# A change to a kernel

A Trainium2 kernel in Tile for eight cores. Each change is traced through the code before it is run; then its result is given, and at the end why.

## The inputs

From the reference program:

~~~python
kernel_name = 'mk_cond_seq_d1_seqx_r2_5cddd0'
~~~

The reference program's inputs, by name, type and shape, before any split over the cores:

~~~text
x: bfloat16 [64, 128, 512]
cond_1024: bfloat16 [64, 512]
L0_cond_norm1_w: bfloat16 [512]
L0_cond_film1_w: bfloat16 [512, 1024]
L0_cond_film1_b: bfloat16 [1024]
L0_cond_q_w: bfloat16 [512, 512]
L0_cond_q_b: bfloat16 [512]
L0_cond_k_w: bfloat16 [512, 512]
L0_cond_k_b: bfloat16 [512]
L0_cond_v_w: bfloat16 [512, 512]
L0_cond_v_b: bfloat16 [512]
L0_cond_proj_w: bfloat16 [512, 512]
L0_cond_proj_b: bfloat16 [512]
L0_cond_norm2_w: bfloat16 [512]
L0_cond_film2_w: bfloat16 [512, 1024]
L0_cond_film2_b: bfloat16 [1024]
L0_cond_mlp_w1: bfloat16 [512, 2048]
L0_cond_mlp_b1: bfloat16 [2048]
L0_cond_mlp_w2: bfloat16 [2048, 512]
L0_cond_mlp_b2: bfloat16 [512]
~~~

## The kernel

This version passes the check below.

~~~python
from concourse import bass, mybir
from concourse.libnrt import (
    PhysicalAddress,
    get_dma_mask_from_physical,
    logical_to_physical_core_id,
)
from concourse.masks import make_identity
P = 128
D = 512
H = 2048
NB = 8
RANKS = [list(range(8))]
BF = mybir.dt.bfloat16
F32 = mybir.dt.float32
ALU = mybir.AluOpType
ACTF = mybir.ActivationFunctionType
AX = mybir.AxisListType
ENG = mybir.EngineType
ALL = ("core_a", "core_b", "hbm")
L = "L0_cond_"
EPS = 1e-6
SCALE = D ** -0.5
def input_shard_spec():
    return {
        "x": (ALL, None, None),
        L + "film1_w": (None, ALL),
        L + "film2_w": (None, ALL),
        L + "k_w": (ALL, None),
        L + "proj_w": (None, ALL),
    }
def route_to_rank0(arm):
    lg = arm.logical
    root = logical_to_physical_core_id(lg - lg % 8, arm.node_id_4 & 1, trn_type="TRN2")
    pa = PhysicalAddress.from_phys(root)
    mask = 0 if lg % 8 == 0 else get_dma_mask_from_physical(arm.pa.phys, root)
    return lg % 8, pa, mask
def kernel(tc, ins, outs):
    nc = tc.nc
    out = outs[0]
    w = {k[len(L):]: v for k, v in ins.items() if k.startswith(L)}
    x_in, cond_in = ins["x"], ins["cond_1024"]
    def after(ins_, dep):
        tc.add_manual_dep(
            ins_.ins, dep.ins.name,
            mybir.DependencyInfo(mybir.DependencyClass.Sync, mybir.DependencyReason.DATA),
            reason="order of loads")
    with (
        tc.tile_pool(name="const", bufs=1) as cp,
        tc.tile_pool(name="work", bufs=2) as wp,
        tc.tile_pool(name="mm", bufs=4, space=bass.MemoryType.PSUM) as pm,
        tc.tile_pool(name="tp", bufs=2, space=bass.MemoryType.PSUM) as pt,
        tc.tile_pool(name="sc", bufs=2, space=bass.MemoryType.PSUM) as psc,
        tc.manual_schedule(),
    ):
        wk = cp.tile([64, D], BF, name="wk")
        wq = cp.tile([P, 4, D], BF, name="wq", tag="ta")
        cond = cp.tile([64, D], BF, name="cond")
        fw = cp.tile([P, 2, 4, P], BF, name="fw")
        xa = [cp.tile([P, 4, D], BF, name="x%d" % h) for h in range(2)]
        wv = cp.tile([P, 4, D], BF, name="wv", tag="tb")
        wpj = cp.tile([P, 4, 64], BF, name="wpj")
        qv = w["q_w"][:, :].rearrange("(t p) d -> p t d", p=P)
        xv = x_in[:, :, :].rearrange("b p d -> p b d")
        wvv = w["v_w"][:, :].rearrange("(t p) d -> p t d", p=P)
        nc.scalar.dma_start(out=wq[:, 0:2], in_=qv[:, 0:2])
        nc.sync.dma_start(out=wk[:], in_=w["k_w"][:, :])
        nc.scalar.dma_start(out=wq[:, 2:4], in_=qv[:, 2:4])
        nc.sync.dma_start(out=cond[:], in_=cond_in[:, :])
        nc.sync.dma_start(out=fw[:, 0], in_=w["film1_w"][:, :].rearrange("(t p) f -> p t f", p=P))
        nc.sync.dma_start(out=xa[0][:, 0:2], in_=xv[:, 0:2])
        nc.sync.dma_start(out=xa[0][:, 2:4], in_=xv[:, 2:4])
        nc.sync.dma_start(out=wpj[:], in_=w["proj_w"][:, :].rearrange("(t p) d -> p t d", p=P))
        nc.sync.dma_start(out=wv[:], in_=wvv)
        def rows_tile(names, nm):
            n = sum(w[k].shape[0] // P for k in names)
            t = cp.tile([n, P], BF, name=nm)
            r = 0
            for k in names:
                m = w[k].shape[0] // P
                nc.gpsimd.dma_start(out=t[r:r + m, :], in_=w[k][:].rearrange("(k p) -> k p", p=P))
                at[k] = r
                r += m
            return t, n
        at = {}
        zeros = cp.tile([P, D], BF, name="zeros")
        nc.vector.memset(zeros[:], 0.0)
        one = cp.tile([1, 1], BF, name="one")
        nc.vector.memset(one[:], 1.0)
        ident = cp.tile([P, P], BF, name="ident")
        make_identity(nc, ident[:])
        vecq, nq = rows_tile(("q_b", "v_b"), "vecq")
        veca, na = rows_tile(("film1_b", "norm1_w"), "veca")
        mhalf = cp.tile([P, 8], F32, name="mhalf")
        nc.vector.memset(mhalf[:], -0.5)
        fr = [cp.tile([P, 8, 8], F32, name="fr%d" % k) for k in range(2)]
        prod = [cp.tile([P, 5, 8, 64], BF, name="prod%d" % k) for k in range(2)]
        def turned(src, nm):
            tps = pt.tile([P, 4, 64], BF, name="tps")
            for t in range(4):
                nc.tensor.transpose(tps[:, t], src[:, t * P:(t + 1) * P], ident[:64, :64])
            c = cp.tile([P, 4, 64], BF, name=nm)
            nc.vector.tensor_copy(c[:], tps[:])
            return c
        def film_shard(k):
            ps = psc.tile([P, 64], F32, name="fps", tag="sps")
            for t in range(4):
                nc.tensor.matmul(ps[:], fw[:, k, t], condT[:, t], start=t == 0, stop=t == 3)
            fl = cp.tile([P, 64], F32, name="fl%d" % k)
            nc.vector.tensor_copy(fl[:], ps[:])
            return fl
        def columns(src, n, nm, dt):
            ps = pt.tile([P, 64], BF, name="tps")
            nc.tensor.transpose(ps[:, :n], src[:], ident[:n, :n])
            c = cp.tile([P, n], dt, name=nm)
            nc.vector.tensor_copy(c[:], ps[:, :n])
            return c
        def turn_block(src, lt, it, eng, pool, tag):
            tps = pool.tile([P, 4, P], BF, name="tw", tag=tag)
            for dt in range(4):
                nc.tensor.transpose(tps[:, dt], src[:, it, dt * P:(dt + 1) * P], ident[:])
            o = lt[:, :, it * P:(it + 1) * P]
            if eng:
                nc.scalar.copy(o, tps[:])
            else:
                nc.vector.tensor_copy(o, tps[:])
        def weight_product(lt, rhs, bias):
            ps = psc.tile([P, 5, 64], F32, name="wps", tag="sps")
            for it in range(4):
                for dt in range(4):
                    nc.tensor.matmul(ps[:, it], lt[:, dt, it * P:(it + 1) * P], rhs[:, dt], start=dt == 0, stop=dt == 3)
            for dt in range(4):
                nc.tensor.matmul(ps[:, 4], bias[:, dt:dt + 1].to_broadcast([P, P]), rhs[:, dt], start=dt == 0, stop=dt == 3)
            return ps
        scl, shf = [None, None], [None, None]
        def film_cols(k, c):
            fb, nw = at["film%d_b" % (k + 1)], at["norm%d_w" % (k + 1)]
            f = cp.tile([P, 8, 8], F32, name="film%d" % k)
            nc.vector.tensor_tensor(f[:], fr[k][:], c[:, fb:fb + 8].unsqueeze(2).to_broadcast([P, 8, 8]), op=ALU.add)
            s = cp.tile([P, 4, 8], F32, name="scl%d" % k)
            nc.vector.scalar_tensor_tensor(s[:], f[:, 0:4], 1.0, c[:, nw:nw + 4].unsqueeze(2).to_broadcast([P, 4, 8]), op0=ALU.add, op1=ALU.mult)
            scl[k], shf[k] = s, f[:, 4:8, :]
        def square_sum(src, acc, dve):
            junk = wp.tile([P, D], BF, name="junk%d" % dve)
            if dve:
                return nc.vector.scalar_tensor_tensor(junk[:], src, 1.0 / D, src, op0=ALU.mult, op1=ALU.mult, accum_out=acc)
            else:
                nc.scalar.activation(junk[:], src, ACTF.Square, scale=float(D ** -0.5), accum_out=acc)
        def rstd_of(ss, n, nm):
            v = cp.tile([P, n], F32, name=nm + "v")
            nc.gpsimd.tensor_scalar(v[:], ss, 1.0, EPS, op0=ALU.mult, op1=ALU.add)
            r = cp.tile([P, n], F32, name=nm)
            nc.gpsimd.tensor_tensor(r[:], v[:], mhalf[:, :n], op=ALU.pow)
            return r
        def scaled(src, rstd):
            xn = wp.tile([P, D], BF, name="xn", bufs=4)
            nc.vector.tensor_scalar(xn[:], src, rstd, None, op0=ALU.mult)
            return xn
        def turn_tokens(xn, pool, tag):
            ps = pool.tile([P, 4, P], BF, name="tps", tag=tag)
            for t in range(4):
                nc.tensor.transpose(ps[:, t], xn[:, t * P:(t + 1) * P], ident[:])
            return ps
        def normed_T(xn, k, b, hT, c, act=False):
            film_out(turn_tokens(xn, pt, "tps"), k, b, hT, c, act)
        def film_out(ps, k, b, hT, c, act=False):
            for t in range(4):
                o = hT[:, t, c * P:(c + 1) * P]
                if act:
                    nc.scalar.activation(o, ps[:, t], ACTF.Identity, scale=scl[k][:, t, b:b + 1], bias=shf[k][:, t, b:b + 1])
                else:
                    nc.vector.tensor_scalar(o, ps[:, t], scl[k][:, t, b:b + 1], shf[k][:, t, b:b + 1], op0=ALU.mult, op1=ALU.add)
        hT = [cp.tile([P, 4, D], BF, name="hT%d" % h, tag="h%d" % h) for h in range(2)]
        ss = [cp.tile([P, 4], F32, name="ss%d" % h) for h in range(2)]
        with tc.collective(replica_groups=RANKS, shared_outs=[fr[0][:], fr[1][:], prod[0][:], prod[1][:]], sems=4, stream="exchange") as cc:
            def film_send(k, fl):
                inc = cc.remote_dma_broadcast_einops(fr[k][:], fl[:], remote_sem=cc.sems[k], rearrange="R p (S b) -> S p R b")
                cc.wait_inc(cc.sems[k], inc, acquire=[fr[k][:]])
            def prod_send(k, s):
                inc = cc.remote_dma_broadcast_einops(prod[k][:], s[:], remote_sem=cc.sems[2 + k], repeat="R p t j -> S p t R j")
                cc.wait_inc(cc.sems[2 + k], inc, acquire=[prod[k][:]])
                return cc.last_trigger
            def busy(n):
                ps = pm.tile([P, D], F32, name="mm")
                for _ in range(n):
                    nc.tensor.matmul(ps[:], zeros[:, :P], zeros[:], start=True, stop=True)
            busy(6)
            wqT = cp.tile([P, 4, D], BF, name="wqT", tag="tc")
            turn_block(wq, wqT, 0, 0, pm, "mm")
            turn_block(wq, wqT, 1, 1, pm, "mm")
            wkT = turned(wk, "wkT")
            turn_block(wq, wqT, 2, 0, pm, "mm")
            turn_block(wq, wqT, 3, 1, pm, "mm")
            condT = turned(cond, "condT")
            colsq = columns(vecq, nq, "colsq", BF)
            film_send(0, film_shard(0))
            ps = weight_product(wqT, wkT, colsq[:, 0:4])
            square_sum(xa[0][:, 0], ss[0][:, 0:1], 0)
            square_sum(xa[0][:, 1], ss[0][:, 1:2], 1)
            rs = [rstd_of(ss[0][:, 0:2], 2, "rs00")]
            sa = cp.tile([P, 5, 64], BF, name="sa")
            made_a = nc.scalar.copy(sa[:], ps[:])
            sent_a = prod_send(0, sa)
            for h in (0, 2):
                after(nc.sync.dma_start(out=xa[1][:, h:h + 2], in_=xv[:, 4 + h:6 + h]), made_a)
            after(nc.sync.dma_start(out=fw[:, 1], in_=w["film2_w"][:, :].rearrange("(t p) f -> p t f", p=P)), made_a)
            square_sum(xa[0][:, 2], ss[0][:, 2:3], 1)
            square_sum(xa[0][:, 3], ss[0][:, 3:4], 0)
            rs.append(rstd_of(ss[0][:, 2:4], 2, "rs02"))
            busy(3)
            colsa = columns(veca, na, "colsa", F32)
            busy(2)
            wvT = cp.tile([P, 4, D], BF, name="wvT", tag="td")
            xn = [scaled(xa[0][:, i], rs[0][:, i:i + 1]) for i in range(2)]
            film_cols(0, colsa)
            normed_T(xn[0], 0, 0, hT[0], 0, True)
            turned1 = turn_tokens(xn[1], pt, "tps")
            turn_block(wv, wvT, 0, 0, pm, "mm")
            xn = [scaled(xa[0][:, i], rs[1][:, i - 2:i - 1]) for i in range(2, 4)]
            film_out(turned1, 0, 1, hT[0], 1)
            turn_block(wv, wvT, 1, 1, pm, "mm")
            late = [turn_tokens(xn[i], psc, "sps") for i in range(2)]
            turn_block(wv, wvT, 2, 0, pm, "mm")
            film_out(late[0], 0, 2, hT[0], 2)
            film_out(late[1], 0, 3, hT[0], 3, True)
            turn_block(wv, wvT, 3, 1, pm, "mm")
            bps = pt.tile([P, 4], F32, name="bps", tag="tps")
            for t in range(4):
                nc.tensor.matmul(bps[:, t:t + 1], prod[0][0:1, 4, 2 * t:2 * t + 2, :].rearrange("p r j -> p (r j)"), one[:], start=True, stop=True)
            bcol = cp.tile([P, 4], F32, name="bcol")
            nc.vector.tensor_copy(bcol[:], bps[:])
            gT = [cp.tile([P, 4, D], BF, name="gT%d" % h, tag="ta" if h == 0 else "tc") for h in range(2)]
            def g_tile(hf, jt):
                ps = pm.tile([P, D], F32, name="mm")
                for it in range(4):
                    nc.tensor.matmul(ps[:], prod[0][:, it, 2 * jt:2 * jt + 2, :].rearrange("p r j -> p (r j)"), hT[hf][:, it], start=it == 0, stop=it == 3)
                nc.scalar.activation(gT[hf][:, jt], ps[:], ACTF.Identity, bias=bcol[:, jt:jt + 1])
            gp = [pm.tile([P, D], F32, name="mm") for jt in range(4)]
            def g0_part(lo, jt):
                for it in range(4):
                    nc.tensor.matmul(gp[jt][:, lo:lo + 256], prod[0][:, it, 2 * jt:2 * jt + 2, :].rearrange("p r j -> p (r j)"), hT[0][:, it, lo:lo + 256], start=it == 0, stop=it == 3)
                if lo:
                    nc.scalar.activation(gT[0][:, jt], gp[jt][:], ACTF.Identity, bias=bcol[:, jt:jt + 1])
            for jt in range(4):
                g0_part(0, jt)
            square_sum(xa[1][:, 0], ss[1][:, 0:1], 0)
            square_sum(xa[1][:, 1], ss[1][:, 1:2], 0)
            ps = weight_product(wvT, wpj, colsq[:, 4:8])
            sv = cp.tile([P, 5, 64], BF, name="sv")
            nc.vector.tensor_copy(sv[:], ps[:])
            sent_v = prod_send(1, sv)
            square_sum(xa[1][:, 2], ss[1][:, 2:3], 1)
            square_sum(xa[1][:, 3], ss[1][:, 3:4], 1)
            vecb, nb = rows_tile(("film2_b", "norm2_w", "mlp_b1"), "vecb")
            rs = [rstd_of(ss[1][:, j:j + 2], 2, "rs1%d" % j) for j in (0, 2)]
            pb = cp.tile([P, D], BF, name="pb")
            nc.gpsimd.dma_start(out=pb[:], in_=w["proj_b"][:].partition_broadcast(P))
            b2 = cp.tile([P, D], BF, name="b2")
            nc.gpsimd.dma_start(out=b2[:], in_=w["mlp_b2"][:].partition_broadcast(P))
            for jt in range(4):
                g0_part(256, jt)
            film_send(1, film_shard(1))
        w1 = cp.tile([P, 4, H], BF, name="w1")
        for t in range(4):
            after(nc.sync.dma_start(out=w1[:, t], in_=w["mlp_w1"][t * P:(t + 1) * P, :]), sent_v)
        w2 = cp.tile([P, 16, D], BF, name="w2")
        for q in range(4):
            after(nc.sync.dma_start(out=w2[:, 4 * q:4 * q + 4], in_=w["mlp_w2"][512 * q:512 * q + 512, :].rearrange("(t p) d -> p t d", p=P)), sent_v)
        def scores(hf):
            sp = psc.tile([P, 4, P], F32, name="sps", tag="sps")
            for i in range(4):
                for jt in range(4):
                    nc.tensor.matmul(sp[:, i], gT[hf][:, jt, i * P:(i + 1) * P], hT[hf][:, jt, i * P:(i + 1) * P], start=jt == 0, stop=jt == 3)
            mx = wp.tile([P, 4], F32, name="mx")
            nc.vector.reduce_max(mx[:], sp[:], axis=AX.X)
            nmx = wp.tile([P, 4], F32, name="nmx")
            nc.vector.tensor_scalar(nmx[:], mx[:], -SCALE, None, op0=ALU.mult)
            e = wp.tile([P, 4, P], BF, name="e")
            sm = wp.tile([P, 4], F32, name="sm")
            for i in range(4):
                nc.scalar.activation(e[:, i], sp[:, i], ACTF.Exp, bias=nmx[:, i:i + 1], scale=SCALE, accum_out=sm[:, i:i + 1])
            return e, sm
        v = [cp.tile([P, 4, D], BF, name="v%d" % h, tag="tb" if h == 0 else "td") for h in range(2)]
        def values(hf, i):
            ps = pm.tile([P, D], F32, name="mm")
            for it in range(4):
                nc.tensor.matmul(ps[:], hT[hf][:, it, i * P:(i + 1) * P], prod[1][:, it].rearrange("p r j -> p (r j)"), start=it == 0, stop=it == 3)
            nc.scalar.copy(v[hf][:, i], ps[:])
        xb = [cp.tile([P, 4, D], BF, name="xb%d" % h) for h in range(2)]
        def residual(hf):
            for i in range(4):
                nc.gpsimd.tensor_tensor(xb[hf][:, i], xa[hf][:, i], bvp[:].rearrange("p r j -> p (r j)"), op=ALU.add)
        x2 = [cp.tile([P, 4, D], BF, name="x2_%d" % h) for h in range(2)]
        h2T = [None, None]
        ss2 = [cp.tile([P, 4], F32, name="ss2%d" % h) for h in range(2)]
        def attend(hf, e, sm):
            ri = wp.tile([P, 4], F32, name="ri")
            nc.vector.reciprocal(ri[:], sm[:])
            eps = pt.tile([P, 4, P], BF, name="tps")
            for i in range(4):
                nc.tensor.transpose(eps[:, i], e[:, i], ident[:])
            eT = wp.tile([P, 4, P], BF, name="eT")
            nc.vector.tensor_copy(eT[:], eps[:])
            return eT, ri
        def weigh(hf, eT, ri, i):
            ps = pm.tile([P, D], F32, name="mm")
            nc.tensor.matmul(ps[:], eT[:, i], v[hf][:, i], start=True, stop=True)
            nc.vector.scalar_tensor_tensor(x2[hf][:, i], ps[:], ri[:, i:i + 1], xb[hf][:, i], op0=ALU.mult, op1=ALU.add)
        def residual2(hf):
            for i in range(4):
                nc.gpsimd.tensor_tensor(xb[hf][:, i], x2[hf][:, i], b2[:], op=ALU.add)
        g = [cp.tile([P, 16, D], BF, name="gl%d" % hf) for hf in range(2)]
        c1 = at["mlp_b1"]
        def mlp1(hf, hts):
            for ht in hts:
                ps = pm.tile([P, D], F32, name="mm")
                for t in range(4):
                    nc.tensor.matmul(ps[:], w1[:, t, ht * P:(ht + 1) * P], h2T[hf][:, t], start=t == 0, stop=t == 3)
                nc.scalar.activation(g[hf][:, ht], ps[:], ACTF.Gelu, bias=colsb[:, c1 + ht:c1 + ht + 1])
        def mlp2(hf, i, lo, hi):
            ps = pm.tile([P, D], F32, name="mm")
            for ht in range(16):
                nc.tensor.matmul(ps[:, :hi - lo], g[hf][:, ht, i * P:(i + 1) * P], w2[:, ht, lo:hi], start=ht == 0, stop=ht == 15)
            o = xb[hf][:, i, lo:hi]
            nc.vector.tensor_tensor(o, ps[:, :hi - lo], o, op=ALU.add)
            return o
        xn = [scaled(xa[1][:, i], rs[i // 2][:, i % 2:i % 2 + 1]) for i in range(4)]
        normed_T(xn[0], 0, 4, hT[1], 0)
        normed_T(xn[1], 0, 5, hT[1], 1, True)
        bvp = cp.tile([P, 8, 64], BF, name="bvp")
        nc.vector.tensor_tensor(bvp[:], prod[1][:, 4], pb[:].rearrange("p (r j) -> p r j", r=8), op=ALU.add)
        residual(0)
        values(0, 0)
        e0, sm0 = scores(0)
        normed_T(xn[2], 0, 6, hT[1], 2)
        values(0, 1)
        normed_T(xn[3], 0, 7, hT[1], 3)
        values(0, 2)
        values(0, 3)
        at0 = attend(0, e0, sm0)
        colsb = columns(vecb, nb, "colsb", F32)
        film_cols(1, colsb)
        g_tile(1, 0)
        rs = []
        for i in range(4):
            weigh(0, *at0, i)
            square_sum(x2[0][:, i], ss2[0][:, i:i + 1], 0)
            if i % 2:
                rs.append(rstd_of(ss2[0][:, i - 1:i + 1], 2, "rt0%d" % i))
                g_tile(1, 1 + i // 2)
        g_tile(1, 3)
        xn = [scaled(x2[0][:, i], rs[i // 2][:, i % 2:i % 2 + 1]) for i in range(4)]
        residual(1)
        h2T[0] = cp.tile([P, 4, D], BF, name="h2T0", tag="h0")
        normed_T(xn[0], 1, 0, h2T[0], 0)
        values(1, 0)
        e1, sm1 = scores(1)
        for i in range(1, 4):
            normed_T(xn[i], 1, i, h2T[0], i)
            values(1, i)
        mlp1(0, range(0, 2))
        at1 = attend(1, e1, sm1)
        mlp1(0, range(2, 3))
        rs = []
        for i in range(4):
            weigh(1, *at1, i)
            if i % 2:
                mlp1(0, range(3 + i // 2, 4 + i // 2))
                for j in (i - 1, i):
                    square_sum(x2[1][:, j], ss2[1][:, j:j + 1], 1)
                rs.append(rstd_of(ss2[1][:, i - 1:i + 1], 2, "rt1%d" % i))
        residual2(0)
        residual2(1)
        xn = [scaled(x2[1][:, i], rs[i // 2][:, i % 2:i % 2 + 1]) for i in range(4)]
        mlp1(0, range(5, 10))
        h2T[1] = cp.tile([P, 4, D], BF, name="h2T1", tag="h1")
        for i in range(4):
            normed_T(xn[i], 1, 4 + i, h2T[1], i)
            mlp1(0, range(10 + i, 11 + i))
        mlp1(0, range(14, 16))
        outv = out[:, :, :].rearrange("(r c) p d -> c p r d", r=8)
        ga = cp.tile([P, 7, NB, D], BF, name="ga")
        chunks = []
        for hf in range(2):
            if hf:
                mlp1(1, range(16))
            for i in range(4):
                b = 4 * hf + i
                for lo, hi in ((0, D),) if b < 6 else ((0, D // 2), (D // 2, D)):
                    chunks.append((b, lo, hi, mlp2(hf, i, lo, hi)))
        with tc.collective(replica_groups=RANKS, shared_outs=[ga[:]], sems=len(chunks), stream="gather") as cc:
            for arm in tc.SwitchCoreId([ENG.Pool, ENG.SP], n=256):
                rank, root, mask = route_to_rank0(arm)
                if rank:
                    for k, (b, lo, hi, o) in enumerate(chunks):
                        cc.remote_dma(ga[:, rank - 1, b, lo:hi], o, remote_sem=cc.sems[k],
                                      pid=root.pnc, routing_id=root.rid, dma_engine_mask=mask)
                else:
                    cc.wait_entry_barrier(synchronizes=[ga[:]])
                    per = sum(bin(m).count("1") for m in incoming(arm))
                    for k, (b, lo, hi, o) in enumerate(chunks):
                        nc.sync.dma_start(out=outv[b, :, 0, lo:hi], in_=o)
                        cc.wait_inc(cc.sems[k], per, acquire=[ga[:, :, b, lo:hi]])
                        nc.sync.dma_start(out=outv[b, :, 1:8, lo:hi], in_=ga[:, :, b, lo:hi])
def incoming(arm):
    lg = arm.logical
    for r in range(1, 8):
        src = logical_to_physical_core_id(lg - lg % 8 + r, arm.node_id_4 & 1, trn_type="TRN2")
        yield get_dma_mask_from_physical(src, arm.pa.phys)
~~~

## The check

Each version is built for the chip and then run in the instruction-level simulator with its race detector on. The run must end, and the outputs must be finite and agree with the reference within bounds. A version can fail by a data race, a semaphore race, a deadlock, NaN or inf, wrong values, a read of memory that it has not written, or a refusal by the build. The simulator fills memory that was never written with NaN and refuses most reads of bytes that still belong to an earlier tile. Tile gives a tile its slot at its first write; tiles of one tag take their slots in the order in which the code first writes them, while other ready work may be reordered; a deadlock over slots is found when the kernel is built.

## Change 1, to the kernel above

~~~diff
--- before.py
+++ after.py
@@ -48,7 +48,7 @@
         tc.tile_pool(name="const", bufs=1) as cp,
         tc.tile_pool(name="work", bufs=2) as wp,
         tc.tile_pool(name="mm", bufs=4, space=bass.MemoryType.PSUM) as pm,
-        tc.tile_pool(name="tp", bufs=2, space=bass.MemoryType.PSUM) as pt,
+        tc.tile_pool(name="tp", bufs=4, space=bass.MemoryType.PSUM) as pt,
         tc.tile_pool(name="sc", bufs=2, space=bass.MemoryType.PSUM) as psc,
         tc.manual_schedule(),
     ):
@@ -206,6 +206,11 @@
             square_sum(xa[0][:, 2], ss[0][:, 2:3], 1)
             square_sum(xa[0][:, 3], ss[0][:, 3:4], 0)
             rs.append(rstd_of(ss[0][:, 2:4], 2, "rs02"))
+            vecb, nb = rows_tile(("film2_b", "norm2_w", "mlp_b1"), "vecb")
+            pb = cp.tile([P, D], BF, name="pb")
+            nc.gpsimd.dma_start(out=pb[:], in_=w["proj_b"][:].partition_broadcast(P))
+            b2 = cp.tile([P, D], BF, name="b2")
+            nc.gpsimd.dma_start(out=b2[:], in_=w["mlp_b2"][:].partition_broadcast(P))
             busy(3)
             colsa = columns(veca, na, "colsa", F32)
             busy(2)
@@ -214,15 +219,13 @@
             film_cols(0, colsa)
             normed_T(xn[0], 0, 0, hT[0], 0, True)
             turned1 = turn_tokens(xn[1], pt, "tps")
-            turn_block(wv, wvT, 0, 0, pm, "mm")
             xn = [scaled(xa[0][:, i], rs[1][:, i - 2:i - 1]) for i in range(2, 4)]
             film_out(turned1, 0, 1, hT[0], 1)
-            turn_block(wv, wvT, 1, 1, pm, "mm")
-            late = [turn_tokens(xn[i], psc, "sps") for i in range(2)]
-            turn_block(wv, wvT, 2, 0, pm, "mm")
+            late = [turn_tokens(xn[i], pt, "tps") for i in range(2)]
             film_out(late[0], 0, 2, hT[0], 2)
             film_out(late[1], 0, 3, hT[0], 3, True)
-            turn_block(wv, wvT, 3, 1, pm, "mm")
+            turn_block(wv, wvT, 0, 0, psc, "sps")
+            turn_block(wv, wvT, 1, 1, psc, "sps")
             bps = pt.tile([P, 4], F32, name="bps", tag="tps")
             for t in range(4):
                 nc.tensor.matmul(bps[:, t:t + 1], prod[0][0:1, 4, 2 * t:2 * t + 2, :].rearrange("p r j -> p (r j)"), one[:], start=True, stop=True)
@@ -242,21 +245,20 @@
                     nc.scalar.activation(gT[0][:, jt], gp[jt][:], ACTF.Identity, bias=bcol[:, jt:jt + 1])
             for jt in range(4):
                 g0_part(0, jt)
+            turn_block(wv, wvT, 2, 0, psc, "sps")
+            turn_block(wv, wvT, 3, 1, psc, "sps")
+            square_sum(xa[1][:, 2], ss[1][:, 2:3], 1)
+            square_sum(xa[1][:, 3], ss[1][:, 3:4], 1)
             square_sum(xa[1][:, 0], ss[1][:, 0:1], 0)
             square_sum(xa[1][:, 1], ss[1][:, 1:2], 0)
+            g0_part(256, 0)
             ps = weight_product(wvT, wpj, colsq[:, 4:8])
             sv = cp.tile([P, 5, 64], BF, name="sv")
             nc.vector.tensor_copy(sv[:], ps[:])
+            rs12 = rstd_of(ss[1][:, 2:4], 2, "rs12")
             sent_v = prod_send(1, sv)
-            square_sum(xa[1][:, 2], ss[1][:, 2:3], 1)
-            square_sum(xa[1][:, 3], ss[1][:, 3:4], 1)
-            vecb, nb = rows_tile(("film2_b", "norm2_w", "mlp_b1"), "vecb")
-            rs = [rstd_of(ss[1][:, j:j + 2], 2, "rs1%d" % j) for j in (0, 2)]
-            pb = cp.tile([P, D], BF, name="pb")
-            nc.gpsimd.dma_start(out=pb[:], in_=w["proj_b"][:].partition_broadcast(P))
-            b2 = cp.tile([P, D], BF, name="b2")
-            nc.gpsimd.dma_start(out=b2[:], in_=w["mlp_b2"][:].partition_broadcast(P))
-            for jt in range(4):
+            rs = [rstd_of(ss[1][:, 0:2], 2, "rs10"), rs12]
+            for jt in range(1, 4):
                 g0_part(256, jt)
             film_send(1, film_shard(1))
         w1 = cp.tile([P, 4, H], BF, name="w1")
@@ -329,8 +331,8 @@
         bvp = cp.tile([P, 8, 64], BF, name="bvp")
         nc.vector.tensor_tensor(bvp[:], prod[1][:, 4], pb[:].rearrange("p (r j) -> p r j", r=8), op=ALU.add)
         residual(0)
+        e0, sm0 = scores(0)
         values(0, 0)
-        e0, sm0 = scores(0)
         normed_T(xn[2], 0, 6, hT[1], 2)
         values(0, 1)
         normed_T(xn[3], 0, 7, hT[1], 3)
~~~

### Trace

**Step 1. The hunks in order.**
- Hunk 1: pool `tp` goes from `bufs=2` to `bufs=4`. It is in PSUM and carries tag "tps". `mm` stays at 4 and `sc` at 2.
- Hunk 2: `vecb`, `pb` and `b2` with their gpsimd DMAs move ahead of `busy(3)`.
- Hunk 3: all four `turn_block(wv, ...)` calls leave `pm`/"mm". Blocks 0 and 1 go to `psc`/"sps" after `film_out(late[1], ...)`. The `late` tiles move from `psc`/"sps" to `pt`/"tps".
- Hunk 4: blocks 2 and 3 go to "sps" after `g0_part(0, jt)`. The square sums of `xa[1]` are reordered, `g0_part(256, 0)` moves before `weight_product`, `rs12` is made early and `rs` is built as a list.
- Hunk 5: `scores(0)` now precedes `values(0, 0)`.

**Step 2. Does PSUM hold the pools of hunk 1?** Tags are counted per pool.
- `pm` has only "mm": `turn_block(wq, ...)` puts its 1024 B tiles there, and `busy`, `gp`, `g_tile`, `values`, `weigh`, `mlp1` and `mlp2` all use `pm.tile([P, D], F32, name="mm")`. One tile is 512 × 4 = 2048 B, a whole bank. Four slots take 4 banks.
- `psc` has only "sps". Its largest tile is `psc.tile([P, 4, P], F32, name="sps", tag="sps")`, 4 × 128 × 4 = 2048 B. Two slots take 2 banks.
- `pt` has only "tps": `[P, 4, 64]` BF (512 B), `[P, 64]` BF (128 B), `[P, 4, P]` BF (1024 B) and `bps` at 16 B. The largest is 1024 B.

A PSUM tile of up to 2048 B is padded to one bank, so each "tps" slot takes 2048 B whichever of these tiles it holds. Before: 4 + 2 + 2 = 8 banks, 16384 B. After: 4 + 4 + 2 = 10 banks, 20480 B. The Trainium skill's page on PSUM gives 8 banks of 2 KiB per partition, 16384 B. The excess is 4096 B.

**Step 3. Can the excess be avoided by packing?** Unpadded, four "tps" slots of 1024 B would take 4096 B, and 8192 + 4096 + 4096 = 16384 B would fit exactly. That coincidence makes the question a real one. It would put two live tiles in one bank: `turned1` could be read by VectorE in `film_out` while TensorE transposes `late[0]` into the other half. The Trainium skill's page on PSUM says that two engines at once on one bank and quadrant collide, even at disjoint columns. The padding to a bank, by which two live tiles never share one, rules that layout out. All three pools are opened in the same `with` and stay open to the end of the kernel, so none can reuse another's banks. By the stated rule the request is 10 banks out of 8.

**Step 4. Do the moved loads of hunk 2 have their names and bytes?** `rows_tile(("film2_b", "norm2_w", "mlp_b1"), "vecb")` uses `at` and `w`, both defined earlier. It makes 8 + 4 + 16 = 28 rows, and `columns(vecb, nb, "colsb", F32)` still comes later. `pb` is first read at `bvp`, `b2` in `residual2`; each is written whole by its broadcast DMA. The tiles are the same ones, in `cp` with one slot each, so SBUF does not grow. DMAs from gpsimd into SBUF are legal, and Tile orders their readers.

**Step 5. Do the "tps" tiles of hunk 3 run out?** With four slots, the order is `colsa`, `normed_T(xn[0])`, `turned1`, `late[0]`, `late[1]`, `bps`. `colsa`'s slot is freed by its `tensor_copy`, which needs nothing later. `late[1]` needs the fifth allocation in this run, hence a slot freed by `colsa` or an earlier tile. `bps` then waits for a slot freed by the readers of `normed_T(xn[0])`'s tile, of `turned1` or of a `late` tile. No cycle appears. The `xn` tag has 4 slots with 4 tiles here, released by the transposes.

**Step 6. Do the "sps" tiles cycle?** The order of first writes is `fps` 0, `wps` for q, wv blocks 0, 1, 2, 3, `wps` for v, `fps` 1, then the `sps` of scores 0. With two slots, block 0 waits for `fl0`'s copy, block 1 for `sa`'s copy, block 2 for block 0's or block 1's copy, and `wps` v for block 2's or block 3's copy. `fps` 1 waits for the other of these two copies. Every releasing instruction stands earlier in program order on its queue than the waiter's dependents, so nothing loops.

**Step 7. Are all of `wvT`'s columns written before `weight_product(wvT, ...)`?** Blocks `it` = 0, 1, 2, 3 write columns 0:128 through 384:512, all four above the call. The scalar and vector engines read PSUM in bf16 and write SBUF, both allowed.

**Step 8. Does `gp` survive hunk 4?** The four `gp` tiles hold all "mm" slots from `g0_part(0, 0)` on. Nothing between there and the last `g0_part(256, 3)` now asks for "mm", since the wv blocks went to "sps" and `weight_product` also uses "sps". In `g0_part(256, 0)` the `start` matmul clears the bank's bits, but the group at columns 0:256 has already stopped, and clearing bits leaves data alone. The activation then reads all 512 columns, written by both parts.

**Step 9. Is `rs` still indexed rightly?** `rs = [rstd_of(ss[1][:, 0:2], ...), rs12]`, with `rs12` from `ss[1][:, 2:4]`. The reader uses `rs[i // 2][:, i % 2:i % 2 + 1]`: i = 0 gives `rs10` column 0, i = 2 gives `rs12` column 0, i = 3 column 1. Each square sum stands above its reader, and the names "rs10" and "rs12" stay distinct.

**Step 10. Hunk 5.** `scores(0)` reads `gT[0]` and `hT[0]`, complete by then; `values(0, 0)` reads `prod[1]`, acquired in `prod_send(1, sv)`. `attend` comes after all four `values(0, i)`. The swap changes neither the "sps" nor the "mm" order in a harmful way.

**Step 11. Weighing.** The dataflow of hunks 2 to 5 closes everywhere it was followed. The only fault is the space request of hunk 1: 10 padded banks against 8. It does not depend on the schedule and is met when slots are placed, before anything runs. The residual doubt is that half-bank slots would fit exactly and the new code is arranged around four of them. The forecast is that the build refuses the kernel for lack of PSUM.

Verdict before the run: the build refuses it (chance of passing: 17 in 100).

### Result

The version was refused by the build.

~~~text
ValueError: Not enough space for pool "sc" with 4 kb per partition, max_allocated=0 in MemoryType.PSUM. There was 0 banks left
Pool allocated at kernel.py:61
~~~

## Trying a fix

Step 2 found it: `mm` and `tp` at `bufs=4` take all 8 banks, so "sc", whose two slots are the message's 4 kb, finds 0 left. The `tp` line is the fault; `gp` needs four "mm" slots, so `tp` must return to two.

~~~diff
--- before.py
+++ after.py
@@ -49,5 +49,5 @@
         tc.tile_pool(name="work", bufs=2) as wp,
         tc.tile_pool(name="mm", bufs=4, space=bass.MemoryType.PSUM) as pm,
-        tc.tile_pool(name="tp", bufs=4, space=bass.MemoryType.PSUM) as pt,
+        tc.tile_pool(name="tp", bufs=2, space=bass.MemoryType.PSUM) as pt,
         tc.tile_pool(name="sc", bufs=2, space=bass.MemoryType.PSUM) as psc,
         tc.manual_schedule(),
~~~

The pools now ask for 4 + 2 + 2 = 8 banks. With two "tps" slots, `late[0]` and `late[1]` wait for the activations on `xn[0]` and for `film_out(turned1, ...)`, in whichever order these finish, and `bps` for `film_out(late[0], ...)` or `film_out(late[1], ...)`; each release stands earlier in the code, so no cycle forms. The moved blocks, sums, loads and `scores(0)` stay as changed. The remaining risk is a fault in that reordering, such as around the sends, which the refusal hid. Chance of passing: 86 in 100.

The patched version passed the check.

The run confirms that 4 + 2 + 2 banks build and that the moved lines pass together; nothing was run on a chip. The patch cures the fault and gives up only hunk 1, with its two extra "tps" slots for transposes ahead of their readers. The cause's "`tp` must return to two" holds only while `sc` keeps `bufs=2`: three slots for `tp` and one for `sc` also total 8, untried.

## Why change 1 failed

The deciding rule joins two facts: the Trainium skill's PSUM page gives 8 banks of 2 KiB per partition, and Tile pads each PSUM slot to a whole bank. Pools open at the same time add up. Before the change, `tp` at `bufs=2` made the three pools fill the 8 banks exactly, with none to spare for a wider pool.

On a chip. The build refuses this version, so no program exists and nothing reaches a chip.

The trace in hindsight. Step 2 decided it, and the recount agrees. Step 3 found the exact fit of half-bank slots and rejected it by the padding rule; the refusal settles that doubt.

One step is false in a detail. Step 8 says the `gp` tiles "hold all "mm" slots from `g0_part(0, 0)` on"; a slot is given at the first write, so `g0_part(0, 0)` takes one and all four are held only from `g0_part(0, 3)`. Its conclusion stands.

The first build stopped at the pools and tested none of the slot orders or values of steps 4 to 10. The patched version ran and bears out their conclusions for hunks 2 to 5 taken together. Step 5 counted with four "tps" slots; with two, the waits come earlier in the order, and there is still no cycle.

To carry over. When a change raises `bufs` of a PSUM pool, round every slot up to a whole 2 KiB bank and add up all pools open at once against 8 banks, whatever the tiles' own bytes come to.
